# A change to a kernel

A Trainium2 kernel in Tile for eight cores. Each change is traced through the code before it is run; then its result is given, and at the end why.

## The inputs

From the reference program:

~~~python
kernel_name = 'mk_flamingo_gated_d1_seqx_r8_66cfca'
~~~

The reference program's inputs, by name, type and shape, before any split over the cores:

~~~text
x: bfloat16 [32, 64, 128]
ctx_1024: bfloat16 [32, 64, 128]
g_xattn: bfloat16 [1]
g_ffn: bfloat16 [1]
L0_xattn_Wq: bfloat16 [128, 128]
L0_xattn_bq: bfloat16 [128]
L0_xattn_Wk: bfloat16 [128, 128]
L0_xattn_bk: bfloat16 [128]
L0_xattn_Wv: bfloat16 [128, 128]
L0_xattn_bv: bfloat16 [128]
L0_xattn_Wo: bfloat16 [128, 128]
L0_xattn_bo: bfloat16 [128]
L0_ffn_router_w: bfloat16 [128, 8]
L0_ffn_expert_bias: bfloat16 [8]
L0_ffn_w1: bfloat16 [8, 128, 128]
L0_ffn_w2: bfloat16 [8, 128, 128]
L0_ffn_w3: bfloat16 [8, 128, 128]
L0_ffn_sw1: bfloat16 [128, 128]
L0_ffn_sw2: bfloat16 [128, 128]
L0_ffn_sw3: bfloat16 [128, 128]
~~~

## The kernel

This version passes the check below.

~~~python
from contextlib import ExitStack
import numpy as np
from concourse import bass, mybir
from concourse.libnrt import PhysicalAddress, get_dma_mask_from_physical, logical_to_physical_core_id
from concourse.masks import make_identity
F32 = mybir.dt.float32
BF16 = mybir.dt.bfloat16
ALU = mybir.AluOpType
ACT = mybir.ActivationFunctionType
AX = mybir.AxisListType
POOL = mybir.EngineType.Pool
P = 128
NT = 2
NE = 8
EPS = 1e-5
SCALE = float(1.0 / np.sqrt(8.0))
ORDER = """
wu:T wu:T wu:T wu:T wu:T wu:T wu:T wu:T wu:T wu:T wu:T wu:T wu:T wu:T wu:T wu:T wu:T wu:T bn0:D aggr0:D bn1:D
lnln0:A aggr1:D lnexp0:A lnln1:A lnexp1:A wu:T wu:T wkT_p:T wu:T wu:T wu:T wu:T cT_p:T wqT_p:T xn_0:D ctxT_:D
wkT_:A wu:T wu:T wu:T wu:T xnT_p0:T xn_1:D wq4_:A xnT_0:D wu:T K_p:T xnT_p1:T xnT_1:D tgexp:A wu:T q_pB0:T
bqm_:P tgA:D q_pA0:T wvT_p:T kT_:A COLL:P q_pA1:T q_pB1:T tgB:D qA0:D woC_p:T wvT_:D tgC:D qB0:A qA1:A woCT_:A
qB1:D wu:T sqB0:T V_p:T xc1:P sqA0:T V1:A wu:T stB0:T mx30:D V0:A m30:T ex30:A mx20:D m20:T sqB1:T mx00:D
ex20:A stA0:T m00:T mx10:D m10:T mx31:D av20:T mx21:D ex00:A av30:T ex10:A sqA1:T xc0:P stB1:T rec_B0:D m31:T
m21:T mx01:D stA1:T av00:T mx11:D m01:T nrmB0:D ex31:A ex21:A av10:T rec_A0:D ex01:A m11:T av21:T av31:T
nrmA0:D ex11:A silutab:A rec_B1:D bvw:T bos_:D av01:T nrmB1:D av11:T oT_p0:T rec_A1:D ycTb0:T ycb0:T oT_0:D
yb0:T nrmA1:D yc_p0:T ycT_p0:T ycT_0:D oT_p1:T ycTb1:T oT_1:D ycb1:T lg0:T sqr0:A ycT_p1:T ycT_1:A rmx_0:D
yc_p1:T pw0:P lgm_0:D xn2_0:D yb1:T wu:T wu:T wu:T lg1:T y_p1:T rmx_1:D wu:T wu:T zT_p0:T lgm_1:D sqr1:A th_0:A
zT_0:D pw1:P den_0:D rc_0:D wu:T wu:T wu:T wu:T wu:T sh0:T ee_0:D th_1:A den_1:D rS_0:D xn2_1:A sbi_0:D rc_1:D
ha0:T wu:T zT_p1:T ssh0:A hb0:T y_p0:T zT_1:D ee_1:D ub0:T ha1:T top_0:D sia0:A ef_0:P sib0:A sh1:T ash0:D
gate_0:D gb_pb0:T sia1:A dns0:T ua0:T rS_1:D sbi_1:D top_1:D wu:T wu:T gb_pa0:T ab0:D ef_1:P hb1:T gate_1:D
aa0:D gbb0:A ua1:T agb20:P wu:T gb_pa1:T ssh1:A gba0:A ash1:D aa1:D dns1:T ub1:T aga20:D aga00:P agb00:P
gb_pb1:T sib1:A dna00:T gba1:A dna20:T gbb1:A wu:T wu:T dnb00:T ab1:D aga01:D dnb20:T agb01:D aga21:P fin0:A
wu:T dna01:T dna21:T agb21:D dnb01:T dnb21:T fin1:A
""".split()
BANK = dict(
    wkT=0, wqT=2, cT=1, wvT=4, woC=5, bvw=2, K=1, V=4, xnT0=3, qA0=0, qB0=3, sq00=6, sq10=1, st00=6, st10=3,
    oA0=0, sq20=0, sq30=3, st20=2, st30=5, oB0=2, oT0=0, y0=4, yc0=6, ycT0=2, lg0=2, zT0=6, sh0=6, ha0=0, ua0=2,
    gba0=1, hb0=2, ub0=5, gbb0=6, xnT1=2, qA1=1, qB1=2, sq01=0, sq11=1, st01=3, st11=4, oA1=3, sq21=4, sq31=0,
    st21=6, st31=5, oB1=6, oT1=3, y1=3, yc1=1, ycT1=0, lg1=0, zT1=1, sh1=0, ha1=1, ua1=6, gba1=2, hb1=5, ub1=0,
    gbb1=1,
)
SENDS = (0, 1)
def input_shard_spec():
    return {
        "x": (("core_a", "core_b", "hbm"), None, None),
        "ctx_1024": (("core_a", "core_b", "hbm"), None, None),
    }
def kernel(tc, ins, outs):
    nc = tc.nc
    x, ctx, out = ins["x"], ins["ctx_1024"], outs[0]
    with (
        tc.sbuf_pool(name="const", bufs=1) as cp,
        tc.psum_pool(name="psum", bufs=1) as pp,
        tc.manual_schedule(),
        ExitStack() as stack,
    ):
        ps = {}
        def bank(name, shape, dtype=F32):
            ps[name] = pp.tile(shape, dtype, name="ps_" + name, tag=f"bank{BANK[name]}", bufs=1)
            return ps[name]
        def sb(name, shape, dtype=BF16):
            return cp.tile(shape, dtype, name=name)
        def per_tile(name, shape, dtype=BF16):
            return [sb(f"{name}{t}", shape, dtype) for t in range(NT)]
        def copy(eng, dst, src):
            (nc.scalar.copy if eng == "A" else nc.vector.tensor_copy)(dst, src)
        x_sb = sb("x_sb", [P, NT, 2, P])
        c_sb = sb("c_sb", [P, NT, P])
        w_q, w_k, w_v, w_o = (sb(n, [P, P]) for n in ("w_q", "w_k", "w_v", "w_o"))
        bq, bqm, hm = sb("bq", [P, 1]), sb("bqm", [P, 4], F32), sb("hm", [P, 4], F32)
        bvo, gg, eb = sb("bvo", [P, 2]), sb("gg", [P, 2]), sb("eb", [P, NE])
        sw13 = sb("sw13", [P, 2, P])
        rw = sb("rw", [P, NE])
        w1, w2, w3 = (sb(n, [P, NE, P]) for n in ("w1", "w2", "w3"))
        sw2 = sb("sw2", [P, P])
        xr = x.rearrange("b s d -> (b s) d").rearrange("(t p) d -> p t d", p=P)
        cr = ctx.rearrange("b s d -> (b s) d").rearrange("(t p) d -> p t d", p=P)
        def diag_q(ap):
            return ap.rearrange("p (i c) -> p i c", c=136)[:, :, 0:P].rearrange("p i (j e) -> p i j e", e=32)[:, :, :, 0:8]
        nc.sync.dma_start(out=x_sb[:, :, 1, :], in_=xr)
        nc.sync.dma_start(out=w_k[:], in_=ins["L0_xattn_Wk"][:, :])
        nc.sync.dma_start(out=c_sb[:], in_=cr)
        nc.sync.dma_start(out=w_q[:], in_=ins["L0_xattn_Wq"][:, :])
        nc.sync.dma_start(out=bq[:], in_=ins["L0_xattn_bq"][:].unsqueeze(1))
        nc.sync.dma_start(out=gg[:, 0:1], in_=ins["g_xattn"][:].partition_broadcast(P))
        nc.sync.dma_start(out=gg[:, 1:2], in_=ins["g_ffn"][:].partition_broadcast(P))
        nc.sync.dma_start(out=w_v[:], in_=ins["L0_xattn_Wv"][:, :])
        nc.sync.dma_start(out=w_o[:], in_=ins["L0_xattn_Wo"][:, :])
        nc.sync.dma_start(out=sw13[:, 0, :], in_=ins["L0_ffn_sw1"][:, :])
        nc.sync.dma_start(out=sw13[:, 1, :], in_=ins["L0_ffn_sw3"][:, :])
        nc.sync.dma_start(out=w1[:], in_=ins["L0_ffn_w1"].rearrange("e d h -> d e h"))
        nc.sync.dma_start(out=w3[:], in_=ins["L0_ffn_w3"].rearrange("e d h -> d e h"))
        nc.sync.dma_start(out=sw2[:], in_=ins["L0_ffn_sw2"][:, :])
        nc.sync.dma_start(out=w2[:], in_=ins["L0_ffn_w2"].rearrange("e d h -> d e h"))
        pid = nc.sync.partition_id()
        warm = pp.tile([P, P], F32, name="warm", tag="warm", bufs=1)
        warm_sb = sb("warm_sb", [P, P])
        nc.vector.memset(warm_sb[:], 0.0)
        nc.scalar.preload_act_table_set("natural_log_exp_and_others")
        ident = sb("ident", [P, P])
        make_identity(nc, ident[:])
        gath = [nc.dram_tensor(f"gath{t}", [8, P, P], BF16) for t in range(NT)]
        vbd = sb("vbd", [P, NT, 16, 2, 9])
        wq4 = sb("wq4", [P, 4 * 136])
        epsb, epsq = sb("epsb", [P, 1], F32), sb("epsq", [P, 1], F32)
        mhalf = sb("mhalf", [P, 1], F32)
        ci = sb("ci", [P, 2, P])
        nc.vector.memset(epsb[:], EPS)
        nc.vector.memset(epsq[:], float(np.sqrt(EPS / P)))
        nc.vector.memset(wq4[:], 0.0)
        nc.vector.tensor_scalar(ci[:, 0, :], ident[:], -1.0 / P, None, ALU.add)
        nc.vector.tensor_copy(ci[:, 1, :], ident[:])
        nc.vector.tensor_reduce(hm[:], ident[:].rearrange("p (j i d) -> p i j d", i=4, d=8), axis=AX.XY, op=ALU.add)
        nc.vector.memset(vbd[:], 0.0)
        nc.gpsimd.dma_start(out=bvo[:, 0:1], in_=ins["L0_xattn_bv"][:].unsqueeze(1))
        nc.gpsimd.dma_start(out=bvo[:, 1:2], in_=ins["L0_xattn_bo"][:].unsqueeze(1))
        nc.gpsimd.dma_start(out=rw[:], in_=ins["L0_ffn_router_w"][:, :])
        nc.gpsimd.dma_start(out=eb[:], in_=ins["L0_ffn_expert_bias"][:].partition_broadcast(P))
        nc.gpsimd.memset(mhalf[:], -0.5)
        nc.gpsimd.memset(vbd[0:64, :, :, 0, 8:9], 1.0)
        nc.gpsimd.memset(vbd[64:128, :, :, 1, 8:9], 1.0)
        cc = [None]
        wkT, wvT = sb("wkT", [P, P]), sb("wvT", [P, P])
        woCT = sb("woCT", [P, 2, P])
        ctxT = sb("ctxT", [P, NT, P])
        mv, rs = per_tile("mv", [P, 2], F32), per_tile("rs", [P, 1], F32)
        tg, bos = sb("tg", [P, 2], F32), sb("bos", [P, 1])
        st6 = per_tile("st6", [P, 6], F32)
        xn, xnT = per_tile("xn", [P, P]), per_tile("xnT", [P, P])
        kT = sb("kT", [P, NT * P])
        qt4 = per_tile("qt4", [P, 4, P])
        mneg = per_tile("mneg", [P, 4, 4])
        pt = per_tile("pt", [P, 4, 4, 64])
        rec = per_tile("rec", [64, 2, 8, 2], F32)
        on, oT = per_tile("on", [64, 2, 16, 8]), per_tile("oT", [P, P])
        x2j, ycT = per_tile("x2j", [P, P]), per_tile("ycT", [P, P])
        var, rs2, rS, S = (per_tile(n, [P, 1], F32) for n in ("var", "rs2", "rS", "S"))
        rmx = per_tile("rmx", [P, 1], F32)
        lgm, th, den, rc, ee, ef, sbi, top = (
            per_tile(n, [P, NE], F32) for n in ("lgm", "th", "den", "rc", "ee", "ef", "sbi", "top"))
        gate, gates = per_tile("gate", [P, NE]), per_tile("gates", [P, NE, P])
        xn2, zT = per_tile("xn2", [P, P]), per_tile("zT", [P, P])
        sil, act = (per_tile(n, [P, NE + 1, P]) for n in ("sil", "act"))
        actg = per_tile("actg", [P, NE, P])
        osb = per_tile("osb", [P, P])
        one = {}
        two = {}
        def stage(table):
            def deco(f):
                table[f.__name__] = f
                return f
            return deco
        def transpose_to(name, srcs, shape):
            b = bank(name, shape, BF16)
            for k, s in enumerate(srcs):
                nc.tensor.transpose(b[:, k] if len(shape) == 3 else b[:], s, ident[:])
        @stage(one)
        def COLL(e):
            cc[0] = stack.enter_context(
                tc.collective(replica_groups=[list(range(8))], shared_outs=[g[:, :, :] for g in gath], sems=NT))
        @stage(one)
        def wu(e):
            nc.tensor.matmul(warm[:], lhsT=warm_sb[:], rhs=warm_sb[:], start=True, stop=True)
        @stage(one)
        def wc(e):
            nc.tensor.matmul(warm[0:64, :], lhsT=warm_sb[:, 0:64], rhs=warm_sb[:], start=True, stop=True)
        @stage(one)
        def bqm_(e):
            (nc.gpsimd if e == "P" else nc.vector).tensor_scalar(bqm[:], hm[:], bq[:], None, ALU.mult)
        @stage(one)
        def wkT_p(e):
            transpose_to("wkT", [w_k[:]], [P, P])
        @stage(one)
        def wkT_(e):
            copy(e, wkT[:], ps["wkT"][:])
        @stage(one)
        def wqT_p(e):
            transpose_to("wqT", [w_q[:]], [P, P])
        @stage(one)
        def wq4_(e):
            copy(e, diag_q(wq4[:]), ps["wqT"][:].rearrange("p (j i d) -> p i j d", i=4, d=8))
        @stage(one)
        def cT_p(e):
            transpose_to("cT", [c_sb[:, t, :] for t in range(NT)], [P, NT, P])
        @stage(one)
        def ctxT_(e):
            copy(e, ctxT[:], ps["cT"][:])
        @stage(one)
        def wvT_p(e):
            transpose_to("wvT", [w_v[:]], [P, P])
        @stage(one)
        def wvT_(e):
            copy(e, wvT[:], ps["wvT"][:])
        @stage(one)
        def woC_p(e):
            b = bank("woC", [P, 2, P])
            nc.tensor.matmul(b[:], lhsT=w_o[:], rhs=ci[:], start=True, stop=True)
        @stage(one)
        def woCT_(e):
            if e == "A":
                nc.scalar.activation(woCT[:], ps["woC"][:], ACT.Copy, scale=tg[:, 0:1])
            else:
                nc.vector.tensor_scalar(woCT[:], ps["woC"][:], tg[:, 0:1], None, ALU.mult)
        @stage(one)
        def bvw(e):
            b = bank("bvw", [P, 1])
            nc.tensor.matmul(b[:], lhsT=woCT[:, 1, :], rhs=bvo[:, 0:1], start=True, stop=True)
        @stage(one)
        def bos_(e):
            nc.vector.scalar_tensor_tensor(bos[:], bvo[:, 1:2], tg[:, 0:1], ps["bvw"][:], ALU.mult, ALU.add)
        @stage(one)
        def K_p(e):
            b = bank("K", [P, NT, P])
            nc.tensor.matmul(b[:], lhsT=wkT[:], rhs=ctxT[:], start=True, stop=True)
        @stage(one)
        def kT_(e):
            copy(e, kT[:], ps["K"][:])
        @stage(one)
        def V_p(e):
            b = bank("V", [P, NT, P])
            for t in range(NT):
                nc.tensor.matmul(b[:, t, :], lhsT=ctxT[:, t, :], rhs=wvT[:], start=True, stop=True)
        @stage(two)
        def V(b, e):
            sl = slice(64 * b, 64 * b + 64)
            copy(e, vbd[sl, :, :, b, 0:8], ps["V"][sl].rearrange("p t (h d) -> p t h d", d=8))
        @stage(two)
        def lnln(t, e):
            nc.scalar.activation(rs[t][:], mv[t][:, 1:2], ACT.Ln, bias=epsb[:])
        @stage(two)
        def lnexp(t, e):
            nc.scalar.activation(rs[t][:], rs[t][:], ACT.Exp, scale=-0.5)
        @stage(one)
        def tgexp(e):
            nc.scalar.activation(tg[:], gg[:], ACT.Exp, scale=2.0)
        @stage(one)
        def tgA(e):
            nc.vector.tensor_scalar(tg[:], tg[:], 1.0, None, ALU.add)
        @stage(one)
        def tgB(e):
            nc.vector.reciprocal(tg[:], tg[:])
        @stage(one)
        def tgC(e):
            nc.vector.tensor_scalar(tg[:], tg[:], -2.0, 1.0, ALU.mult, ALU.add)
        @stage(one)
        def silutab(e):
            nc.scalar.preload_act_table_set("silu_and_others")
        @stage(two)
        def bn(t, e):
            nc.vector.bn_stats(st6[t][:], x_sb[:, t, 1, :])
        @stage(two)
        def aggr(t, e):
            nc.vector.bn_aggr(mv[t][:], st6[t][:])
        @stage(two)
        def xn_(t, e):
            nc.vector.tensor_scalar(xn[t][:], x_sb[:, t, 1, :], mv[t][:, 0:1], rs[t][:], ALU.subtract, ALU.mult)
        @stage(two)
        def xc(t, e):
            (nc.gpsimd if e == "P" else nc.vector).tensor_scalar(
                x_sb[:, t, 0, :], x_sb[:, t, 1, :], mv[t][:, 0:1], None, ALU.subtract)
        @stage(two)
        def xnT_p(t, e):
            transpose_to(f"xnT{t}", [xn[t][:]], [P, P])
        @stage(two)
        def xnT_(t, e):
            copy(e, xnT[t][:], ps[f"xnT{t}"][:])
        def per_half(f):
            for h in range(2):
                two[f.__name__ + "AB"[h]] = (lambda h: lambda t, e: f("AB"[h], h, t, e))(h)
        def per_j(f):
            for j in range(4):
                two[f"{f.__name__}{j}"] = (lambda j: lambda t, e: f(j, t, e))(j)
        @per_half
        def q_p(n, h, t, e):
            b = bank(f"q{n}{t}", [P, 2, P])
            for i in range(2):
                c = P * (2 * h + i)
                nc.tensor.matmul(b[:, i, :], lhsT=wq4[:, c:c + P], rhs=xnT[t][:], start=True, stop=True)
        @per_half
        def q(n, h, t, e):
            hs = slice(2 * h, 2 * h + 2)
            if e == "A":
                for i in range(2):
                    nc.scalar.activation(
                        qt4[t][:, 2 * h + i], ps[f"q{n}{t}"][:, i], ACT.Identity, bias=bqm[:, 2 * h + i:2 * h + i + 1])
            else:
                nc.vector.tensor_tensor(
                    qt4[t][:, hs], ps[f"q{n}{t}"][:], bqm[:, hs].unsqueeze(2).to_broadcast([P, 2, P]), ALU.add)
        def rows(j):
            return slice(32 * j, 32 * j + 32)
        def batches(t):
            for k in range(2):
                yield slice(64 * k, 64 * k + 64), slice(P * t + 64 * k, P * t + 64 * k + 64)
        @per_half
        def sq(n, h, t, e):
            js = (2 * h, 2 * h + 1)
            b = {j: bank(f"sq{j}{t}", [P, 4, 64]) for j in js}
            for i in range(4):
                for j in js:
                    for s, sk in batches(t):
                        nc.tensor.matmul(b[j][s, i], lhsT=qt4[t][rows(j), i, s], rhs=kT[rows(j), sk], start=True, stop=True)
        @per_j
        def mx(j, t, e):
            nc.vector.tensor_reduce(mneg[t][:, j], ps[f"sq{j}{t}"][:], axis=AX.X, op=ALU.max, negate=True)
        @per_half
        def st(n, h, t, e):
            js = (2 * h, 2 * h + 1)
            b = {j: bank(f"st{j}{t}", [P, 4, 64]) for j in js}
            for j in js:
                for s, sk in batches(t):
                    nc.tensor.matmul(b[j][s], lhsT=kT[rows(j), sk], rhs=qt4[t][rows(j), :, s], start=True, stop=False)
        @per_j
        def m(j, t, e):
            for i in range(4):
                for s, sk in batches(t):
                    nc.tensor.matmul(
                        ps[f"st{j}{t}"][s, i, :], lhsT=mneg[t][:, j, i:i + 1].to_broadcast([P, 64]),
                        rhs=ident[:, s], start=False, stop=(i == 3))
        @per_j
        def ex(j, t, e):
            nc.scalar.activation(pt[t][:, j], ps[f"st{j}{t}"][:], ACT.Exp, scale=SCALE)
        @per_j
        def av(j, t, e):
            n = f"o{'AB'[j // 2]}{t}"
            if j % 2 == 0:
                bank(n, [64, 8, 2, 9])
            for i in range(4):
                nc.tensor.matmul(ps[n][:, 4 * (j % 2) + i], lhsT=pt[t][:, j, i, :], rhs=vbd[:, t, 4 * j + i], start=True, stop=True)
        @per_half
        def rec_(n, h, t, e):
            nc.vector.reciprocal(rec[t][:, h], ps[f"o{n}{t}"][:, :, :, 8])
        @per_half
        def nrm(n, h, t, e):
            nc.vector.tensor_tensor(
                on[t][:, :, 8 * h:8 * h + 8, :].rearrange("p b h d -> p h b d"), ps[f"o{n}{t}"][:, :, :, 0:8],
                rec[t][:, h].unsqueeze(3).to_broadcast([64, 8, 2, 8]), ALU.mult)
        @stage(two)
        def oT_p(t, e):
            b = bank(f"oT{t}", [P, 2, 64], BF16)
            for k in range(2):
                nc.tensor.transpose(b[:, k, :], on[t][:, k].rearrange("p h d -> p (h d)"), ident[0:64, 0:64])
        @stage(two)
        def oT_(t, e):
            copy(e, oT[t][:], ps[f"oT{t}"][:].rearrange("p b q -> p (b q)"))
        def y_start(name, k, t):
            b = bank(f"{name}{t}", [P, P])
            nc.tensor.matmul(b[:], lhsT=ident[:], rhs=x_sb[:, t, k, :], start=True, stop=False)
            nc.tensor.matmul(b[:], lhsT=bos[:].to_broadcast([P, P]), rhs=ci[:, k, :], start=False, stop=False)
        def y_add(name, k, t):
            nc.tensor.matmul(ps[f"{name}{t}"][:], lhsT=oT[t][:], rhs=woCT[:, k, :], start=False, stop=(k == 0))
        @stage(two)
        def ycb(t, e):
            y_start("yc", 0, t)
        @stage(two)
        def yb(t, e):
            y_start("y", 1, t)
        @stage(two)
        def yc_p(t, e):
            y_add("yc", 0, t)
        @stage(two)
        def y_p(t, e):
            y_add("y", 1, t)
        @stage(two)
        def ycTb(t, e):
            b = bank(f"ycT{t}", [P, P])
            nc.tensor.matmul(b[:], lhsT=x_sb[:, t, 0, :], rhs=ident[:], start=True, stop=False)
            nc.tensor.matmul(b[:], lhsT=ci[:, 0, :], rhs=bos[:].to_broadcast([P, P]), start=False, stop=False)
        @stage(two)
        def ycT_p(t, e):
            nc.tensor.matmul(ps[f"ycT{t}"][:], lhsT=woCT[:, 0, :], rhs=oT[t][:], start=False, stop=True)
        @stage(two)
        def ycT_(t, e):
            copy(e, ycT[t][:], ps[f"ycT{t}"][:])
        @stage(two)
        def sqr(t, e):
            nc.scalar.activation(
                x2j[t][:], ps[f"yc{t}"][:], ACT.Square, scale=float(1 / np.sqrt(P)), bias=epsq[:], accum_out=var[t][:])
        @stage(two)
        def pw(t, e):
            nc.gpsimd.tensor_tensor(rs2[t][:], var[t][:], mhalf[:], ALU.pow)
        @stage(two)
        def xn2_(t, e):
            if e == "A":
                nc.scalar.activation(xn2[t][:], ps[f"yc{t}"][:], ACT.Copy, scale=rs2[t][:])
            else:
                nc.vector.tensor_scalar(xn2[t][:], ps[f"yc{t}"][:], rs2[t][:], None, ALU.mult)
        @stage(two)
        def zT_p(t, e):
            transpose_to(f"zT{t}", [xn2[t][:]], [P, P])
        @stage(two)
        def zT_(t, e):
            copy(e, zT[t][:], ps[f"zT{t}"][:])
        @stage(two)
        def sh(t, e):
            b = bank(f"sh{t}", [P, 2, P])
            for k in range(2):
                nc.tensor.matmul(b[:, k, :], lhsT=sw13[:, k, :], rhs=zT[t][:], start=True, stop=True)
        @stage(two)
        def lg(t, e):
            b = bank(f"lg{t}", [P, NE])
            nc.tensor.matmul(b[:], lhsT=ycT[t][:], rhs=rw[:], start=True, stop=True)
        @stage(two)
        def rmx_(t, e):
            nc.vector.tensor_reduce(rmx[t][:], ps[f"lg{t}"][:], axis=AX.X, op=ALU.max)
        @stage(two)
        def lgm_(t, e):
            nc.vector.tensor_scalar(lgm[t][:], ps[f"lg{t}"][:], rmx[t][:], -0.5, ALU.subtract, ALU.mult)
        @stage(two)
        def th_(t, e):
            nc.scalar.activation(th[t][:], lgm[t][:], ACT.Tanh, scale=rs2[t][:])
        @stage(two)
        def den_(t, e):
            nc.vector.tensor_scalar(den[t][:], th[t][:], 1.0, None, ALU.add)
        @stage(two)
        def rc_(t, e):
            nc.vector.reciprocal(rc[t][:], den[t][:])
        @stage(two)
        def ee_(t, e):
            nc.vector.tensor_scalar(ee[t][:], rc[t][:], -0.5, 0.0, ALU.add, ALU.add, accum_out=S[t][:])
        @stage(two)
        def sbi_(t, e):
            nc.vector.scalar_tensor_tensor(sbi[t][:], eb[:], S[t][:], ee[t][:], ALU.mult, ALU.add)
        @stage(two)
        def top_(t, e):
            nc.vector.max(top[t][:], sbi[t][:])
        @stage(two)
        def rS_(t, e):
            nc.vector.reciprocal(rS[t][:], S[t][:])
        @stage(two)
        def ef_(t, e):
            (nc.gpsimd if e == "P" else nc.vector).tensor_scalar(
                ef[t][:], ee[t][:], rS[t][:], tg[:, 1:2], ALU.mult, ALU.mult)
        @stage(two)
        def gate_(t, e):
            nc.vector.scalar_tensor_tensor(gate[t][:], sbi[t][:], top[t][:, 1:2], ef[t][:], ALU.is_ge, ALU.mult)
        @stage(two)
        def ssh(t, e):
            nc.scalar.activation(sil[t][:, NE, :], ps[f"sh{t}"][:, 0, :], ACT.Silu)
        @stage(two)
        def ash(t, e):
            nc.vector.scalar_tensor_tensor(act[t][:, NE, :], ps[f"sh{t}"][:, 1, :], tg[:, 1:2], sil[t][:, NE, :], ALU.mult, ALU.mult)
        def down(t, lhsT, w, last):
            nc.tensor.matmul(ps[f"y{t}"][:], lhsT=lhsT, rhs=w, start=False, stop=last)
        @stage(two)
        def dns(t, e):
            down(t, act[t][:, NE, :], sw2[:], False)
        def per_q(f):
            for q in range(2):
                two[f.__name__ + "ab"[q]] = (lambda q: lambda t, e: f("ab"[q], slice(4 * q, 4 * q + 4), t, e))(q)
        def up(name, w, q, t):
            b = bank(name, [P, 4, P])
            for k in range(4):
                nc.tensor.matmul(b[:, k, :], lhsT=w[:, q.start + k, :], rhs=zT[t][:], start=True, stop=True)
        @per_q
        def h(n, q, t, e):
            up(f"h{n}{t}", w1, q, t)
        @per_q
        def u(n, q, t, e):
            up(f"u{n}{t}", w3, q, t)
        @per_q
        def si(n, q, t, e):
            nc.scalar.activation(sil[t][:, q, :], ps[f"h{n}{t}"][:], ACT.Silu)
        @per_q
        def a(n, q, t, e):
            nc.vector.tensor_tensor(act[t][:, q, :], sil[t][:, q, :], ps[f"u{n}{t}"][:], ALU.mult)
        @per_q
        def gb_p(n, q, t, e):
            b = bank(f"gb{n}{t}", [P, 4, P])
            for k in range(4):
                x = q.start + k
                nc.tensor.matmul(b[:, k, :], lhsT=gate[t][:, x:x + 1].to_broadcast([P, P]), rhs=ident[:], start=True, stop=True)
        @per_q
        def gb(n, q, t, e):
            copy(e, gates[t][:, q, :], ps[f"gb{n}{t}"][:])
        def gated(t, k, e):
            (nc.gpsimd if e == "P" else nc.vector).tensor_tensor(
                actg[t][:, k:k + 2, :], act[t][:, k:k + 2, :], gates[t][:, k:k + 2, :], ALU.mult)
        def down2(t, k):
            for x in (k, k + 1):
                down(t, actg[t][:, x, :], w2[:, x, :], x == NE - 1)
        for k, n in ((0, "a0"), (2, "a2"), (4, "b0"), (6, "b2")):
            two["ag" + n] = (lambda k: lambda t, e: gated(t, k, e))(k)
            two["dn" + n] = (lambda k: lambda t, e: down2(t, k))(k)
        @stage(two)
        def fin(t, e):
            copy(e, osb[t][:], ps[f"y{t}"][:])
        for item in ORDER:
            name, eng = item.split(":")
            if name in one:
                one[name](eng)
            else:
                two[name[:-1]](int(name[-1]), eng)
        cc = cc[0]
        for arm in tc.SwitchCoreId([POOL], n=512):
            rank = arm.logical % 8
            root = logical_to_physical_core_id(arm.logical - rank, arm.node_id_4)
            dst = PhysicalAddress.from_phys(root, node_id=arm.node_id_4)
            mask = get_dma_mask_from_physical(int(arm) % 128, root)
            if rank:
                for t in SENDS:
                    cc.remote_dma(
                        gath[t][rank, :, :], osb[t][:], remote_sem=cc.sems[t],
                        pid=dst.pnc, routing_id=dst.rid, dma_engine_mask=mask)
            else:
                cc.wait_entry_barrier(synchronizes=[g[:, :, :] for g in gath])
                tot = 0
                for r in range(1, 8):
                    src = logical_to_physical_core_id(arm.logical + r, arm.node_id_4)
                    tot += bin(get_dma_mask_from_physical(src, int(arm) % 128)).count("1")
                for t in SENDS:
                    cc.wait_inc(cc.sems[t], tot, acquire=[gath[t][:, :, :]])
        stack.close()
        outr = out.rearrange("b s d -> (b s) d").rearrange("(r t p) d -> t r p d", t=NT, p=P)
        for t in SENDS:
            nc.scalar.dma_start(out=outr[t][0], in_=osb[t][:])
        with tc.If(pid == 0):
            for t in SENDS:
                nc.sync.dma_start(out=outr[t][1:8], in_=gath[t][1:8, :, :])
~~~

## The check

Each version is built for the chip and then run in the instruction-level simulator with its race detector on. The run must end, and the outputs must be finite and agree with the reference within bounds. A version can fail by a data race, a semaphore race, a deadlock, NaN or inf, wrong values, a read of memory that it has not written, or a refusal by the build. The simulator fills memory that was never written with NaN and refuses most reads of bytes that still belong to an earlier tile. Tile gives a tile its slot at its first write; tiles of one tag take their slots in the order in which the code first writes them, while other ready work may be reordered; a deadlock over slots is found when the kernel is built.

## Change 1, to the kernel above

~~~diff
--- before.py
+++ after.py
@@ -465,16 +465,16 @@
             nc.vector.tensor_tensor(act[t][:, q, :], sil[t][:, q, :], ps[f"u{n}{t}"][:], ALU.mult)
         @per_q
         def gb_p(n, q, t, e):
-            b = bank(f"gb{n}{t}", [P, 4, P])
+            b = bank(f"gb{n}{t}", [P, 4, P], BF16)
             for k in range(4):
                 x = q.start + k
-                nc.tensor.matmul(b[:, k, :], lhsT=gate[t][:, x:x + 1].to_broadcast([P, P]), rhs=ident[:], start=True, stop=True)
+                nc.tensor.transpose(b[:, k, :], gate[t][:, x:x + 1].to_broadcast([P, P]), ident[:])
         @per_q
         def gb(n, q, t, e):
             copy(e, gates[t][:, q, :], ps[f"gb{n}{t}"][:])
         def gated(t, k, e):
-            (nc.gpsimd if e == "P" else nc.vector).tensor_tensor(
-                actg[t][:, k:k + 2, :], act[t][:, k:k + 2, :], gates[t][:, k:k + 2, :], ALU.mult)
+            nc.vector.tensor_tensor(
+                actg[t][:, k:k + 2, :], act[t][:, k:k + 2, :], ps[f"gb{'ab'[k // 4]}{t}"][:, k % 4:k % 4 + 2, :], ALU.mult)
         def down2(t, k):
             for x in (k, k + 1):
                 down(t, actg[t][:, x, :], w2[:, x, :], x == NE - 1)
~~~

### Trace

1. The diff, line by line.
- `gb_p`: tile `gb{n}{t}` goes from F32 to BF16, shape [P, 4, P] and tag unchanged (`gba0`=bank1, `gbb0`=bank6, `gba1`=bank2, `gbb1`=bank1).
- `gb_p`: four matmuls against `ident` become four transposes of the broadcast gate column.
- `gated`: engine fixed to VectorE; its second input moves from SBUF `gates` to PSUM `ps["gb.."]`, index `k % 4 : k % 4 + 2`. The `gb` copies stay in ORDER, and `gates` is no longer read.

2. Transpose values and legality. Out[m, n] = in[n, m] = gate[n, x] for every m, as the old matmul gave. Input, identity and output are all BF16; the Trainium skill's PSUM page says a transpose writes the input dtype. Each output run is 128 contiguous elements starting at byte 0, 256, 512 or 768, so the two-at-a-time word writes are all aligned. The tile is 1 KiB within one bank. The clearing of bits touches only the tile's own bank, and `y0`, `y1` accumulate in banks 4 and 3. This closes.

3. Indices in `gated`. k=0 gives `gba`, 0:2; k=2 gives `gba`, 2:4; k=4 gives `gbb`, 0:2; k=6 gives `gbb`, 2:4. These match `q.start + k` in `gb_p`. One tensor input comes from PSUM and one from SBUF, which VectorE may take, and the output is SBUF. GpSimd could not read PSUM, but the `P` in `aga00:P` is now ignored. Closed by `nc.vector.tensor_tensor(`.

4. Who writes before the read: `gb_pb0:T` precedes `agb20`, `gb_pa0:T` precedes `aga20`, and so on for tile 1. The names in `ps` are distinct, so `ps["gbb0"]` still names the right tile object. No unwritten bytes are read.

5. Lifetimes are now longer: does any later tile of the same tag get its first write before the last new reader?
- Bank 1: `gba0` is read by `aga20:D aga00:P`, and the next user is `gb_pb1:T`, listed after both. Closes.
- Bank 2: `gba1` is the last tile there. Closes.
- Bank 1 again: `gbb1` is the last tile there. Closes.
- Bank 6: `gbb0=6`, and `ua1=6` follows. ORDER reads `aa0:D gbb0:A ua1:T agb20:P wu:T gb_pa1:T ssh1:A gba0:A ash1:D aa1:D dns1:T ub1:T aga20:D aga00:P agb00:P`. Before the change the last reader of `gbb0` was the copy `gbb0:A`, just ahead of `ua1:T`. Now `agb20` and `agb00` read it, and both come after `ua1`. This stays open.

6. Following bank 6. `bufs=1`, so `ua1` can have its slot only when `gbb0` is released, and a release depends on all accessors of the tile. So the first matmul of `ua1` waits for `agb20` and `agb00`, both on VectorE now.
VectorE's listed order is `aa0`, `agb20`, `ash1`, `aa1`, `aga20`, `aga00`, `agb00`. `agb20` needs `ab0` and `gb_pb0`, both earlier, so it can run. `ash1` needs `sh1` and `ssh1`, which do not need `ua1`.
Then `aa1` reads `ps["ua1"]` through `ps[f"u{n}{t}"][:]`, so it waits for `ua1`. `agb00` stands behind `aa1` on the same in-order queue.
The cycle: `ua1` waits for `agb00`, `agb00` waits behind `aa1`, and `aa1` waits for `ua1`.

7. Could reordering open the cycle? `agb00` has no data dependence on `aa1`, so a free scheduler could lift it. The code opens `tc.manual_schedule()` and emits in ORDER, which names that sequence; under it `agb00` stays behind. Even at the bare allocation, `ua1` asks for the slot of a tile whose readers are still to come in the list.

8. Might it instead show as a stale read, with `ua1` overwriting `gbb0`? That would need the slot to be handed over before the listed readers. Release waits on all accessors, so the slot is held and the result is a wait, not overwritten data.

9. Remaining places. ScalarE's `gb` copies and VectorE's `gated` both read the same banks; the language's bank tracking serialises two engines on one bank within a tensor. The dead `gates` copies are harmless. The collective and its semaphores are untouched.

10. Weighing: values, dtypes and indices hold. The one fault is bank 6, where `gbb0` is kept alive past the first write of `ua1`, and it arises on every run of this fixed order. The forecast is a slot deadlock, found at build.

Verdict before the run: it deadlocks (chance of passing: 4 in 100).

### Result

The version deadlocked.

~~~text
concourse.bass_interp.DeadlockException: Deadlock detected!
Tile ps_ua1_705 (needed by I-706, InstMatmult from kernel.py::453) is waiting for a slot of tag 'bank6' of pool 'psum' (bufs=1); all of that tag's slots are held by ps_gbb0_673.
If the tiles on a line above must be live at the same time, raise bufs= for their tag or give some of them another tag.
Core 0, ins I-707, InstMatmult from kernel.py::453 deadlocked waiting for instruction I-706, InstMatmult from kernel.py::453 to start in instruction I-707
Core 0, ins I-708, InstMatmult from kernel.py::453 deadlocked waiting for instruction I-707, InstMatmult from kernel.py::453 to start in instruction I-708
Core 0, ins I-711, InstMatmult from kernel.py::163 deadlocked waiting for instruction I-709, InstMatmult from kernel.py::453 to start in instruction I-711
Core 0, ins I-713, InstMatmult from kernel.py::471 deadlocked waiting for instruction I-711, InstMatmult from kernel.py::163 to start in instruction I-713
Core 0, ins I-714, InstMatmult from kernel.py::471 deadlocked waiting for instruction I-713, InstMatmult from kernel.py::471 to start in instruction I-714
Core 0, ins I-715, InstMatmult from kernel.py::471 deadlocked waiting for instruction I-714, InstMatmult from kernels/tile_own_5
~~~

## Trying a fix

Steps 5 and 6 found this fault: I-706, the first matmul of `ps_ua1_705`, waits for `bank6`, held by `ps_gbb0_673`. The repair must put both readers of `gbb0`, `agb20` and `agb00`, before `ua1`; moving them in ORDER needs no other bank.

~~~diff
--- before.py
+++ after.py
@@ -29,5 +29,5 @@
 ha0:T wu:T zT_p1:T ssh0:A hb0:T y_p0:T zT_1:D ee_1:D ub0:T ha1:T top_0:D sia0:A ef_0:P sib0:A sh1:T ash0:D
 gate_0:D gb_pb0:T sia1:A dns0:T ua0:T rS_1:D sbi_1:D top_1:D wu:T wu:T gb_pa0:T ab0:D ef_1:P hb1:T gate_1:D
-aa0:D gbb0:A ua1:T agb20:P wu:T gb_pa1:T ssh1:A gba0:A ash1:D aa1:D dns1:T ub1:T aga20:D aga00:P agb00:P
+aa0:D gbb0:A agb20:P agb00:P ua1:T wu:T gb_pa1:T ssh1:A gba0:A ash1:D aa1:D dns1:T ub1:T aga20:D aga00:P
 gb_pb1:T sib1:A dna00:T gba1:A dna20:T gbb1:A wu:T wu:T dnb00:T ab1:D aga01:D dnb20:T agb01:D aga21:P fin0:A
 wu:T dna01:T dna21:T agb21:D dnb01:T dnb21:T fin1:A
~~~

Both moved products need `ab0` and `gb_pb0` and, by the bank tracking, the copy `gbb0:A`, all listed earlier, so `gbb0` is released before `ua1` and `aa1` no longer stands ahead of a reader. Bank 1 still passes from `gba0` to `gbb1` after `aga20` and `aga00`. No space is added. The remaining risk is a second fault that the deadlock hid, in the transpose of a broadcast column or the BF16 PSUM input; both look legal. Chance of passing: 91 in 100.

The patched version passed the check.

The run confirms that the two moved items let the order be built, and that the transposes and the BF16 PSUM reads of `gated` give values within bounds; it was in the simulator, not on a chip. The patch cures the fault for the check and keeps the whole change. In exchange, `ua1` now waits for both products, which stand ahead of `ash1` on VectorE. Listing both readers before `ua1` is one repair and not, as the try put it, a must: the message also names another tag, where a bank is free for it, and by the cycle of step 6 it would likely be enough to list both readers ahead of `aa1`, which was not run. The `gb` copies into `gates`, which nothing reads, could still go.

## Why change 1 failed

A slot is released only after every accessor of its tile, and with `bufs=1` the next tile of the tag cannot be written before that. The rule is Tile's, over the sharing that `BANK` sets up, so in a fixed order all the readers of a tile have to be able to run without the next tile of its tag.

In the first kernel `gated` read `gates` in SBUF, and the copy `gbb0:A`, ahead of `ua1:T`, was the last reader of the bank.

On a chip. The build stops while the instructions are being ordered, so no program exists and nothing reaches a chip.

The trace in hindsight. The forecast of a slot deadlock was right. Steps 5 and 6 decided it and hold. The bank numbers, the byte offsets 0, 256, 512 and 768 and the 1 KiB tile recount.

Step 7 rested on how `tc.manual_schedule()` keeps the order, which no printed line defines; the message supports it for TensorE, and its printed part shows no VectorE line, so that half of the cycle is likely, from the code. The patch moves only `agb20` and `agb00` and passes, which bears out that their place in the order was the fault. The result settles step 8's doubt: the slot was held, not overwritten. Steps 2 to 4, on values, indices and written bytes, were not tested by the failing build. The patched version keeps those lines and passes, which bears them out, and no second fault showed.

To carry over. When a change makes a later stage read a PSUM tile directly instead of its SBUF copy, list the tile's new last reader and check, for each tag with one slot, that no next tile of that tag is written earlier in the fixed order; if one is, follow whether that reader queues behind, or depends on, anything that waits for the next tile.
